# A change to a kernel

A Trainium2 kernel in raw Bass. Each change is traced through the code before it is run; then its result is given, and at the end why.

## The inputs

From the reference program:

~~~python
kernel_name = 'mk_recurrent_d4_jaxref_r8_e2b9bb'
~~~

The reference program's inputs, by name, type and shape:

~~~text
L0_attn_x: float32 [8, 256, 128]
L0_attn_qk_w: float32 [128, 256]
L0_attn_qk_b: float32 [256]
L0_attn_lepe_w: float32 [3, 128, 128]
L0_attn_lepe_b: float32 [128]
L0_ffn_in_proj_w: float32 [384, 128]
L0_ffn_in_proj_b: float32 [384]
L0_ffn_out_w: float32 [128, 128]
L0_ffn_out_b: float32 [128]
L0_ffn_ln1_g: float32 [128]
L0_ffn_ln1_b: float32 [128]
L0_ffn_router_w: float32 [8, 128]
L0_ffn_router_b: float32 [8]
L0_ffn_w1: float32 [8, 128, 128]
L0_ffn_b1: float32 [8, 128]
L0_ffn_w2: float32 [8, 128, 128]
L0_ffn_b2: float32 [8, 128]
L0_ffn_ln2_g: float32 [128]
L0_ffn_ln2_b: float32 [128]
L1_attn_ln_scale: float32 [128]
L1_attn_ln_bias: float32 [128]
L1_attn_W_hidden: float32 [128, 512]
L1_attn_b_hidden: float32 [512]
L1_attn_W_qk: float32 [128, 128]
L1_attn_b_qk: float32 [128]
L1_attn_os_weight: float32 [2, 128]
L1_attn_os_bias: float32 [2, 128]
L1_attn_W_out: float32 [256, 128]
L1_attn_b_out: float32 [128]
L1_ffn_Wr: float32 [128, 8]
L1_ffn_br: float32 [8]
L1_ffn_W1: float32 [8, 128, 512]
L1_ffn_b1: float32 [8, 512]
L1_ffn_W2: float32 [8, 512, 128]
L1_ffn_b2: float32 [8, 128]
L1_ffn_gamma: float32 [128]
L1_ffn_beta: float32 [128]
L1_ffn_token_mask: int32 [4, 256]
L2_attn_Wq: float32 [128, 128]
L2_attn_bq: float32 [128]
L2_attn_Wk: float32 [128, 128]
L2_attn_bk: float32 [128]
L2_attn_Wv: float32 [128, 128]
L2_attn_bv: float32 [128]
L2_ffn_wf: float32 [128, 128]
L2_ffn_uf: float32 [128, 128]
L2_ffn_bf: float32 [128]
L2_ffn_wi: float32 [128, 128]
L2_ffn_ui: float32 [128, 128]
L2_ffn_bi: float32 [128]
L2_ffn_wc: float32 [128, 128]
L2_ffn_uc: float32 [128, 128]
L2_ffn_bc: float32 [128]
L2_ffn_wo: float32 [128, 128]
L2_ffn_uo: float32 [128, 128]
L2_ffn_bo: float32 [128]
L2_ffn_in_c: float32 [128]
L3_attn_Wr: float32 [128, 2]
L3_attn_br: float32 [2]
L3_attn_step_bias: float32 [3]
L3_attn_ln1_g: float32 [128]
L3_attn_ln1_b: float32 [128]
L3_attn_ln2_g: float32 [128]
L3_attn_ln2_b: float32 [128]
L3_attn_ls1: float32 [128]
L3_attn_ls2: float32 [128]
L3_attn_Wqkv: float32 [128, 384]
L3_attn_Wout: float32 [128, 128]
L3_attn_Wgate: float32 [128, 128]
L3_attn_Win_ssm: float32 [128, 256]
L3_attn_conv_w: float32 [128, 1, 4]
L3_attn_conv_b: float32 [128]
L3_attn_Wout_ssm: float32 [128, 128]
L3_attn_Wg: float32 [128, 8]
L3_attn_W1: float32 [8, 128, 256]
L3_attn_W2: float32 [8, 256, 128]
L3_attn_W3: float32 [8, 128, 256]
L3_ffn_norm_scale: float32 [128]
L3_ffn_gate_w: float32 [128, 8]
L3_ffn_gate_b: float32 [8]
L3_ffn_mlp1_w: float32 [8, 128, 512]
L3_ffn_mlp1_b: float32 [8, 512]
L3_ffn_mlp2_w: float32 [8, 256, 128]
L3_ffn_mlp2_b: float32 [8, 128]
~~~

## The kernel

This version passes the check below. Parts that the changes do not touch are left out, as marked.

~~~python
import numpy as np
import concourse.bass as bass
from concourse import mybir
from concourse.alu_op_type import AluOpType as ALU
F32 = mybir.dt.float32
BF16 = mybir.dt.bfloat16
I32 = mybir.dt.int32
ACT = mybir.ActivationFunctionType
AX = mybir.AxisListType.X
P = 128
C = 128
NB, NS = 8, 256
NT = NB * NS // P
TOK = NB * NS
E = 8
EPS = 1e-5
# ... lines 17 to 20 left out
class Mark:
    def __init__(self, total, sem, step):
        self.total, self.sem, self.step = total, sem, step
        self.base = total[0]
    def up(self):
        self.total[0] += 1
        return self.sem, self.step
    def at(self, k):
        return self.sem, (self.base + k + 1) * self.step
    def now(self):
        return self.sem, self.total[0] * self.step
# ... lines 32 to 39 left out
def later(lane, idle):
    for _ in range(idle):
# ... lines 42 to 53 left out
        self.at, n = {}, 0
# ... lines 55 to 114 left out
class Net:
    def __init__(self, nc, ins, out):
        self.nc, self.ins, self.out, self.signals, self.same = nc, ins, out, {}, {}
        for same in (SAME_PE, SAME_DVE, SAME_ACT, SAME_LOAD, SAME_POOL):
            for layer in same:
                for first, name in zip(max(same, key=lambda s: len(s.split())).split(), layer.split()):
                    self.same[name] = first
        sb = self.sbuf
        self.x = sb("x", [P, NT, C])
        self.xn = sb("xn", [P, NT, C])
        self.xT = sb("xT", [P, NB, NS + 2])
        self.s = sb("s", [P, NT, C])
        self.g = sb("g", [P, NT, C])
        self.t1_ids = sb("t1", [P, NT, C + 1])
        self.t1 = self.t1_ids[:, :, 0:C]
        self.tT = sb("tT", [P, TOK])
        self.work = sb("work", [P, 10496])
        self.c = Pack(CONSTS).on(sb("consts", [P, Pack(CONSTS).width]))
        w0, r0, w1, r1, w2, r2, w3, r3 = (Pack(f) for f in (W0, R0, W1, R1, W2, R2, W3, R3))
        wts = sb("weights", [P, max(w0.width + r0.width + w1.width + r1.width, w3.width + r3.width + TOK + NT)])
        self.w0, self.r0 = w0.on(wts, 0), r0.on(wts, w0.width)
        a = w0.width + r0.width
        self.w1, self.r1 = w1.on(wts, a), r1.on(wts, a + w1.width)
        self.w3, self.r3 = w3.on(wts, 0), r3.on(wts, w3.width)
        w2s = sb("weights2", [P, w2.width + r2.width])
        self.w2, self.r2 = w2.on(w2s, 0), r2.on(w2s, w2.width)
        a = w3.width + r3.width
        self.beyond = wts[:, a:a + TOK + NT]
        self.stats = sb("stats", [P, NT, 6])
        self.v = [sb(f"small{i}", [P, NT]) for i in range(15)]
        self.k8 = [sb(f"byexpert{i}", [P, NT, E]) for i in range(8)]
        self.e8 = [sb(f"experts{i}", [P, E]) for i in range(4)]
        self.routes = [(sb(f"idx{n}", [P, 4, NT], I32), sb(f"gates{n}", [P, 2, NT]), sb(f"expert_of{n}", [1, TILES], I32))
                       for n in range(2)]
        self.scrap = sb("scrap", [P, 1])
# ... lines 150 to 156 stand in the diff
        self.zero = sb("zero", [P, C + 1])
        self.bf16_ones = sb("bf16_ones", [P, 128])[:, :]
        self.expert_number = sb("expert_number", [1, TILES], I32)
        self.keep = sb("keep", [P, NT])
        self.back_to = sb("back_to", [P, 2 * TILES], I32)
        self.norm_factor = sb("norm_factor", [P, 4, NT])
        self.banks = nc.alloc_psum_tensor("banks", [P, 8 * 512], F32)
        dt = nc.dram_tensor
        tiles = (24, 1, 40, 40)
        self.xs = [dt(f"xs{n}", (t * P, C + (n != 1)), F32, kind="Internal").ap() for n, t in enumerate(tiles)]
        self.ys = [dt(f"ys{n}", (t * P, C), F32, kind="Internal").ap() for n, t in enumerate((16, 32, 32, 32))]
        self.rows = dt("rows", (TOK, C), F32, kind="Internal").ap()
        self.parts = [dt(f"{n}_parts", (3 * 8, NB, 16 * NS), BF16, kind="Internal").ap() for n in "qk"]
        self.D, self.A, self.G = self.sig("dve_step"), self.sig("act_step"), self.sig("pool_step")
    def sbuf(self, name, shape, dt=F32):
        return self.nc.alloc_sbuf_tensor(name, shape, dt)
    def sig(self, name, step=1):
        name = self.same.get(name, name)
        if name not in self.signals:
            self.signals[name] = ([0], self.nc.alloc_semaphore(f'{len(self.signals)}_{name}'))
        return Mark(*self.signals[name], step)
    def bank(self, i, n=512):
        return self.banks[:, i * 512:i * 512 + n]
    def xT_tile(self, t):
        return self.xT[:, t // 2, 1 + 128 * (t % 2):129 + 128 * (t % 2)]
    def run(self, *stages):
        weave(*[s.pe() for s in stages])
        weave(*[s.dve() for s in stages])
        weave(*[s.act() for s in stages])
        weave(*[s.pool() for s in stages])
        weave(*[s.sp() for s in stages])
class Stage:
    def __init__(self, n):
        self.n, self.c, nc = n, n.c, n.nc
        self.tensor, self.vector, self.scalar, self.gpsimd, self.sync = nc.tensor, nc.vector, nc.scalar, nc.gpsimd, nc.sync
        self.D, self.A, self.G = n.D, n.A, n.G
# ... lines 193 to 213 left out
        return later(self.stage.act(), self.idle)
    def pool(self):
        return self.stage.pool()
    def sp(self):
        return later(self.stage.sp(), self.idle)
class Start(Stage):
    def setup(self):
        n = self.n
        n.x_in = [n.sig(f"x_in{q}", 16) for q in range(4)]
        n.c_in, n.zeroed, n.edge = n.sig("consts_in", 16), n.sig("zeroed"), n.sig("edge")
        n.w_in = {w: n.sig(f"{w}_in", 16) for w in ("w0", "r0", "w1", "r1", "w2", "r2", "w3", "r3")}
        n.cleared = [n.sig(f"cleared{i}", 16) for i in range(4)]
    def load(self, name, pack, rows=False):
        dst, src = pack.tensor[:, pack.start:pack.start + pack.width], self.n.ins[name]
        self.sync.dma_start(dst, src.broadcast_to((P, pack.width)) if rows else src).then_inc(*self.n.w_in[name].up())
    def sp(self):
        n, sp = self.n, self.sync
        x = n.ins["x"].rearrange("(t p) c -> p t c", p=P)
        for q in range(4):
            sp.dma_start(n.x[:, 4 * q:4 * q + 4, :], x[:, 4 * q:4 * q + 4, :]).then_inc(*n.x_in[q].up())
        sp.dma_start(self.c.tensor[:, :], n.ins["consts"]).then_inc(*n.c_in.up())
        self.load("w0", n.w0)
        self.load("r0", n.r0, True)
        sp.wait_ge(*n.zeroed.at(0))
        for i, tiles in enumerate((24, 32, 40, 40)):
            sp.dma_start((n.ys if i == 1 else n.xs)[i].rearrange("(t p) c -> p t c", p=P),
                         grow(n.zero[:, 0:C + (i != 1)], tiles)).then_inc(*n.cleared[i].up())
        self.load("w1", n.w1)
        self.load("r1", n.r1, True)
        self.load("w2", n.w2)
        self.load("r2", n.r2, True)
        yield
    def pool(self):
        n, g = self.n, self.gpsimd
        g.memset(n.zero[:, 0:C], 0.0)
        g.memset(n.bf16_ones, float(np.array(0x3F803F80, np.uint32).view(np.float32)))
        g.memset(n.zero[:, C:C + 1], NOWHERE).then_inc(*n.zeroed.up())
        g.memset(n.scrap[:, :], 0.0)
        g.memset(n.xT[:, :, :], 0.0).then_inc(*n.edge.up())
        yield
class Load3(Start):
    def setup(self):
        pass
    def sp(self):
        n, sp = self.n, self.sync
        sp.wait_ge(*n.gate_made.at(3))
        self.load("w3", n.w3)
        self.load("r3", n.r3, True)
# ... lines 262 to 279 stand in the diff
        self.src, self.dst, self.source, self.gain, self.bias, self.free = src, dst, source, gain, bias, free
        super().__init__(n)
# ... lines 282 to 287 stand in the diff
            return self.gained_d.at(0) if t < 11 else self.gained_p.at(0)
        return self.rows_a.at(t // 3) if t % 3 == 2 else self.rows_d.at(t - t // 3)
    def tile(self, t):
        for s in self.source(t):
            self.vector.wait_ge(*s)
    def dve(self):
        n, v, D, st = self.n, self.vector, self.D, self.n.stats
        diff, both, q, var, rstd, nmr = (n.v[i][:, :] for i in range(6))
        for t in self.tiles:
            self.tile(t)
            v.bn_stats(st[:, t, :], self.src[:, t, :]).then_inc(*D.up())
            yield
        v.wait_ge(*D.now())
        v.tensor_tensor(diff, st[:, :, 1], st[:, :, 4], ALU.subtract).then_inc(*D.up())
        v.tensor_tensor(both, st[:, :, 1], st[:, :, 4], ALU.add)
        v.tensor_tensor(q, st[:, :, 2], st[:, :, 5], ALU.add)
        v.wait_ge(*D.now())
        v.tensor_tensor(diff, diff, diff, ALU.mult).then_inc(*D.up())
# ... lines 306 to 313 stand in the diff
        for s in self.free:
            v.wait_ge(*s)
        v.wait_ge(*self.factors.at(0))
        for t in range(NT):
            if t % 3 != 2:
                v.tensor_scalar(self.dst[:, t, :], self.src[:, t, :], rstd[:, t:t + 1], nmr[:, t:t + 1], ALU.mult,
                                ALU.add).then_inc(*self.rows_d.up())
                yield
        if self.gain is not None:
            d = self.dst[:, 0:11, :]
            v.wait_ge(*self.rows_d.at(10))
            v.wait_ge(*self.rows_a.at(4))
            v.tensor_tensor(d, d, grow(self.gain, 11), ALU.mult).then_inc(*D.up())
            v.wait_ge(*D.now())
            v.tensor_tensor(d, d, grow(self.bias, 11), ALU.add).then_inc(*self.gained_d.up())
        yield
# ... lines 330 to 335 stand in the diff
        for t in range(2, NT, 3):
            a.activation(self.dst[:, t, :], self.src[:, t, :], ACT.Identity, bias=nmr[:, t:t + 1],
                         scale=rstd[:, t:t + 1]).then_inc(*self.rows_a.up())
            yield
    def pool(self):
        if self.gain is not None:
            g, G, d = self.gpsimd, self.G, self.dst[:, 11:NT, :]
            g.wait_ge(*self.rows_d.at(10))
            g.wait_ge(*self.rows_a.at(4))
            g.tensor_tensor(d, d, grow(self.gain, NT - 11), ALU.mult).then_inc(*G.up())
            g.wait_ge(*G.now())
            g.tensor_tensor(d, d, grow(self.bias, NT - 11), ALU.add).then_inc(*self.gained_p.up())
        yield
class Norms(Stage):
    def __init__(self, n, once, twice, source):
        self.once, self.twice, self.source = once, twice, source
        super().__init__(n)
# ... lines 353 to 358 stand in the diff
        if self.once is not None:
            return self.rows_a.at(t)
        return self.rows_a.at(t // 3) if t % 3 == 2 else self.rows_d.at(t - t // 3)
    def late_done(self, t):
        return self.rows_a.at(NT // 3 + t)
    def factor(self, which, t):
        f = self.n.norm_factor
        return f[:, which, t:t + 1], f[:, 2 + which, t:t + 1]
    def on_dve(self, dst, which, t):
        rstd, nmr = self.factor(which, t)
        self.vector.tensor_scalar(dst[:, t, :], self.n.x[:, t, :], rstd, nmr, ALU.mult, ALU.add).then_inc(*self.rows_d.up())
    def on_act(self, dst, which, t):
        rstd, nmr = self.factor(which, t)
        self.scalar.activation(dst[:, t, :], self.n.x[:, t, :], ACT.Identity, bias=nmr, scale=rstd).then_inc(*self.rows_a.up())
    def late(self, t):
        self.on_act(self.n.xn, 0, t)
# ... lines 375 to 382 stand in the diff
            v.bn_stats(st[:, t, :], n.x[:, t, :]).then_inc(*D.up())
        yield
        v.wait_ge(*D.now())
        v.tensor_tensor(diff, st[:, :, 1], st[:, :, 4], ALU.subtract).then_inc(*D.up())
        v.tensor_tensor(both, st[:, :, 1], st[:, :, 4], ALU.add)
        v.tensor_tensor(q, st[:, :, 2], st[:, :, 5], ALU.add)
        v.wait_ge(*D.now())
        v.tensor_tensor(diff, diff, diff, ALU.mult).then_inc(*D.up())
        v.wait_ge(*D.now())
        v.tensor_scalar(q, q, 1.0 / C, EPS, ALU.mult, ALU.add).then_inc(*D.up())
# ... lines 393 to 400 stand in the diff
        yield
        v.wait_ge(*self.factors.at(0))
        for t in range(NT):
            if self.once is not None:
                self.on_dve(self.once, 0, t)
            elif t % 3 != 2:
# ... lines 407 to 412 stand in the diff
                self.on_act(self.twice, 1, t)
        yield
class Turn(Stage):
    def __init__(self, n, src, dst, source, gain=None, bias=None, free=(), banks=(0, 1, 2, 3), pe_free=(), by_dve=(0, 2)):
        self.src, self.dst, self.source, self.gain, self.bias = src, dst, source, gain, bias
        self.by_dve = () if gain is not None else by_dve
        self.free, self.use_banks, self.pe_free = free, banks, pe_free
        super().__init__(n)
    def setup(self):
        n = self.n
        self.turned, self.out_d, self.out_a = n.sig("turned"), n.sig("turned_out_d"), n.sig("turned_out_a")
    def done(self, q):
        if q in self.by_dve:
            return self.out_d.at(self.by_dve.index(q))
        return self.out_a.at([p for p in range(4) if p not in self.by_dve].index(q))
    def pe(self):
        n, pe = self.n, self.tensor
        for s in self.pe_free:
            pe.wait_ge(*s)
        for q in range(4):
            ps = n.bank(self.use_banks[q])
            for p in range(q):
                if self.use_banks[p] == self.use_banks[q]:
                    pe.wait_ge(*self.done(p))
            for r in range(4):
                pe.wait_ge(*self.source(4 * q + r))
                ins = pe.transpose(ps[:, r * 128:(r + 1) * 128], self.src[:, 4 * q + r, :], self.c["ident"])
            ins.then_inc(*self.turned.up())
            yield
    def shaped(self, q):
        d, ps = self.dst(q), self.n.bank(self.use_banks[q])
# ... lines 444 to 489 left out
class Router(Stage):
# ... lines 491 to 507 left out
    def dve_top2(self, lg):
        n, v, D = self.n, self.vector, self.D
        io, u, low, l2 = grow(self.c["iota8"], NT), n.k8[3][:, :, :], n.v[8][:, :], n.k8[4][:, :, :]
        cur = lg
        v.wait_ge(*self.lg.at(0))
        for i in range(2):
            m, oh = n.v[6 + i][:, :], n.k8[1 + i][:, :, :]
# ... lines 515 to 529 left out
    def dve_pair_softmax(self, w1, w2):
        n, v, D, t = self.n, self.vector, self.D, self.n.v[9][:, :]
# ... lines 532 to 537 left out
        v.reciprocal(w1, w1).then_inc(*D.up())
# ... lines 539 to 544 left out
    def pe_prefix(self, k, marks, bank):
        pe, ps = self.tensor, self.n.bank(bank)
        flat = marks[:, :, :].rearrange("p t e -> p (t e)")
        pe.wait_ge(*self.asked.at(k))
        pe.matmul(ps[:, 0:128], self.c["before"], flat, start=True, stop=True)
        pe.matmul(ps[:, 128:256], self.c["ones"], flat, start=True, stop=True).then_inc(*self.summed.up())
    def dve_prefix(self, k, out, bank):
        n, v, D, ps = self.n, self.vector, self.D, self.n.bank(bank)
        tot = n.k8[5][:, :, :].rearrange("p t e -> p (t e)")
        incl = n.k8[7][:, :, :].rearrange("p t e -> p (t e)")
# ... lines 555 to 564 left out
    def dve_place(self, oh, values, out):
        v, D, u = self.vector, self.D, self.n.k8[3][:, :, :]
# ... lines 567 to 570 left out
    def dve_slots(self, ohs, route, bank, pause=0):
        n, v, D = self.n, self.vector, self.D
        idx, gates, expert_of = n.routes[route]
        if len(ohs) == 2:
            v.wait_ge(*D.now())
            v.tensor_tensor(n.k8[4][:, :, :], ohs[0][:, :, :], ohs[1][:, :, :], ALU.add).then_inc(*self.asked.up())
        at = n.k8[6][:, :, :]
        for _ in range(pause):
            yield
        self.dve_prefix(0, at, bank)
        cnt = n.k8[7][:, :, :].rearrange("p t e -> p (t e)").rearrange("p (e t) -> p e t", t=NT)[:, :, NT - 1]
# ... lines 582 to 584 left out
        v.tensor_scalar(n.ei[:, :], n.ei[:, :], 7, 7, ALU.logical_shift_right, ALU.logical_shift_left).then_inc(*D.up())
# ... lines 586 to 603 left out
        v.tensor_scalar(expert_of[:, :], n.tile_n[:, :], float(E - 1), 128.0, ALU.min, ALU.mult).then_inc(*self.tiles.up())
        if self.numbered:
            v.tensor_scalar(n.expert_number[:, :], n.tile_n[:, :], float(E - 1), None, ALU.min).then_inc(*self.tiles.up())
class Dispatch(Stage):
# ... lines 608 to 615 left out
    def pool(self):
# ... lines 617 to 620 left out
        for k in range(NT * self.fan):
# ... lines 622 to 625 left out
            if k == NT and self.ids is not None:
                g.wait_ge(*self.sent.at(NT - 1))
                g.tensor_scalar(self.ids, self.ids, float(TOK), None, ALU.add).then_inc(*self.G.up())
# ... lines 629 to 653 left out
class Ready(Stage):
    def __init__(self, n, function):
        self.function = function
        super().__init__(n)
    def act(self):
        a, n = self.scalar, self.n
        a.wait_ge(*self.A.now())
        a.activation(n.scrap[:, :], n.scrap[:, :], self.function).then_inc(*self.A.up())
        yield
class TurnedGate(Stage):
# ... lines 664 to 666 left out
    def setup(self):
        n = self.n
        self.turned, self.silu, self.back, self.made = (n.sig(f"gate_{s}") for s in ("turned", "silu", "back", "made"))
        n.gate_made = self.made
    def done(self, t):
        return self.made.at(t // 4)
# ... lines 673 to 685 left out
    def act(self):
        n, a = self.n, self.scalar
        for q in range(4):
            a.wait_ge(*self.turned.at(q))
            a.activation(n.tT[:, q * 512:(q + 1) * 512], n.bank(q), ACT.Silu, bias=self.bias, scale=self.gain).then_inc(*self.silu.up())
        yield
    def dve(self):
        n, v, D = self.n, self.vector, self.D
        for q in range(5):
# ... lines 695 to 698 left out
            if q:
                v.wait_ge(D.sem, D.total[0] - (q < 4))
                x = n.x[:, 4 * q - 4:4 * q, :]
                v.tensor_tensor(x, x, n.g[:, 4 * q - 4:4 * q, :], ALU.add).then_inc(*self.made.up())
        yield
class Experts(Stage):
# ... lines 705 to 708 left out
        self.xs, self.ys, self.sources, self.w1, self.w2, self.route, self.before = xs, ys, sources, weights1, weights2, route, before
        super().__init__(n)
    RETURNS, gain, bias = 8, 1.0, 0.0
    def setup(self):
# ... lines 713 to 719 left out
        at = [0]
# ... lines 721 to 723 left out
        self.rows, self.hT, self.hm, self.ha, self.at_ = ([part(w) for _ in range(4)]
                                                          for w in (C + 1, C, self.F, self.F, self.F))
        self.yb = [part(C) for _ in range(self.RETURNS)]
# ... lines 727 to 796 left out
    def act(self):
# ... lines 798 to 813 left out
        if self.A.total[0]:
            a.wait_ge(*self.A.now())
        a.activation(self.n.scrap[:, :], self.n.scrap[:, :], self.BUSY).then_inc(*self.A.up())
# ... lines 817 to 875 left out
class GeluExperts(Experts):
# ... lines 877 to 939 left out
    def act(self):
# ... lines 941 to 952 left out
        a.wait_ge(*self.A.now())
        a.activation(self.n.scrap[:, :], self.n.scrap[:, :], self.BUSY).then_inc(*self.A.up())
# ... lines 955 to 987 left out
class FullExperts(Stage):
# ... lines 989 to 992 left out
    def setup(self):
# ... lines 994 to 998 left out
        w, flat = n.work, [a[:, :, :].rearrange("p t c -> p (t c)") for a in (n.g, n.t1_ids)]
        self.rows = [flat[k // NT][:, k % NT * 128:k % NT * 128 + 128] for k in range(20)]
# ... lines 1001 to 1010 left out
        at = 0
# ... lines 1012 to 1049 left out
    def act(self):
# ... lines 1051 to 1053 left out
        if self.A.total[0]:
            a.wait_ge(*self.A.now())
        a.activation(n.scrap[:, :], n.scrap[:, :], ACT.Gelu).then_inc(*self.A.up())
# ... lines 1057 to 1064 left out
    def dve(self):
# ... lines 1066 to 1076 left out
        for e in range(E + 1):
            turned(e + 1)
            if e:
# ... lines 1080 to 1082 left out
                for r, (k, p, last, _) in enumerate(self.answers(m)):
# ... lines 1084 to 1101 left out
class HeadsAttention(Stage):
    PROJ = (("k", 0), ("k", 1), ("q", 0), ("k", 2), ("k", 3), ("q", 1), ("q", 2), ("q", 3))
    def setup(self):
        n = self.n
        (self.proj, self.v_mm, self.used, self.out_d, self.made_d, self.shifted, self.soft, self.out_a, self.vals, self.exped, self.ctx,
         self.made_p, self.based) = (n.sig(f"mha_{s}") for s in (
             "projected", "v_mm", "used", "q_out", "made", "shifted", "softmax", "k_out", "values", "exp", "context",
# ... lines 1109 to 1121 left out
    def made(self, k):
        before = sum(self.pooled(i) for i in range(k))
# ... lines 1124 to 1135 left out
    def pe(self):
# ... lines 1137 to 1150 left out
        for k in range(32):
            prod = self.prods[k % 6]
            pe.wait_ge(*self.made(k))
# ... lines 1154 to 1170 left out
    def make(self, eng, k, made):
# ... lines 1172 to 1180 left out
        eng.tensor_tensor(*self.product(k)).then_inc(*made.up())
    def dve(self):
        n, v, D = self.n, self.vector, self.D
# ... lines 1184 to 1195 left out
        for g in range(2):
# ... lines 1197 to 1206 left out
            v.reciprocal(self.sm, self.sm).then_inc(*D.up())
# ... lines 1208 to 1211 left out
    def act(self):
# ... lines 1213 to 1223 left out
        for g in range(2):
            a.wait_ge(*self.shifted.at(g))
            a.activation(self.sc[g], self.sc[g], ACT.Exp, scale=float(np.float32(8.0) ** np.float32(-0.5))).then_inc(*self.exped.up())
# ... lines 1227 to 1244 left out
class LinearFeatures(Stage):
# ... lines 1246 to 1248 left out
    def setup(self):
# ... lines 1250 to 1252 left out
        at = [3600]
# ... lines 1254 to 1256 left out
        self.e, self.r, self.uek, self.rotk = ([part(512) for _ in range(2)] for _ in range(4))
# ... lines 1258 to 1321 left out
        n, v, D, c = self.n, self.vector, self.D, self.c
# ... lines 1323 to 1392 left out
class LinearRows(Stage):
# ... lines 1394 to 1418 left out
    def dve(self):
        n, v, D = self.n, self.vector, self.D
        heads = lambda a: a.rearrange("p (r h e) -> p r h e", r=4, e=16)
        rows = lambda a: a.rearrange("p (r c) -> p r c", c=C)
        for _ in range(4):
            yield
        for j in range(4):
# ... lines 1426 to 1428 left out
            v.reciprocal(self.zz, self.zz).then_inc(*D.up())
# ... lines 1430 to 1435 left out
            for _ in range(5):
# ... lines 1437 to 1459 left out
class Route0(Router):
# ... lines 1461 to 1464 left out
    def pe(self):
        n = self.n
        self.pe_logits(lambda t: n.tT[:, t * 128:(t + 1) * 128], n.w0["router"], self.free + [self.turn.done(q) for q in range(4)], 4)
        self.pe_prefix(0, n.k8[1], 5)
        yield
    def dve(self):
        n, v, D = self.n, self.vector, self.D
        lg, io, oh = n.k8[0][:, :, :], grow(self.c["iota8"], NT), n.k8[1][:, :, :]
# ... lines 1473 to 1476 left out
        self.dve_place(n.k8[2][:, :, :], io, i2)
# ... lines 1478 to 1483 left out
        yield from self.dve_slots([n.k8[1]], 0, 5)
# ... lines 1485 to 1489 left out
        n, v, D = self.n, self.vector, self.D
# ... lines 1491 to 1499 left out
class SumNorm(Norm):
    def tile(self, t):
        n, v, D = self.n, self.vector, self.D
        for s in self.source(t):
            v.wait_ge(*s)
        v.tensor_tensor(n.t1[:, t, :], n.t1[:, t, :], n.g[:, t, :], ALU.add).then_inc(*D.up())
        v.wait_ge(*D.now())
def layer0(n):
    n.run(Start(n))
    n.norm0 = Norm(n, n.x, n.xn, lambda t: [n.x_in[t // 4].at(0)])
    n.run(n.norm0)
    n.turn = Turn(n, n.xn, lambda q: n.xT[:, 2 * q:2 * q + 2, 1:1 + NS], n.norm0.done, free=[n.edge.at(0)], pe_free=[n.c_in.at(0)])
    n.run(n.turn)
    heads = HeadsAttention(n)
    n.run(heads)
    out = HeadsOut(n, heads)
    norm = Norm(n, n.t1, n.t1, lambda t: [out.added.at(t)])
    n.run(out, norm)
    conv = LocalConv(n, out)
    n.run(conv)
    n.turn = Turn(n, n.t1, lambda q: n.tT[:, q * 512:(q + 1) * 512], norm.done, n.w0["ln1_g"], n.w0["ln1_b"], free=[out.mm.at(NT - 1)])
    n.run(n.turn)
    route = Route0(n, [conv.s.at(1)])
    n.run(route)
    sent = Dispatch(n, "0", n.t1_ids, n.xs[0], 0, 1, [n.cleared[0].at(0), route.placed.at(0)], ids=n.t1_ids[:, :, C])
    features = LinearFeatures(n, route.asked.at(0))
    n.run(sent, features)
    experts = GeluExperts(n, n.xs[0], n.ys[0], [sent.done(), route.tiles.at(1), features.kv.at(3)], n.w0["w1"], n.w0["w2"], n.w0["b1"],
                          n.r0["b2"], n.w0["ln1_g"], n.w0["ln1_b"], 0)
    experts.turn_banks, experts.y_banks, experts.mid_bank = (2,), (7,), 3
    rows = LinearRows(n, features, conv)
    gained = GainRows(n, sent)
# ... lines 1532 to 1540 stand in the diff
class SquaredAttention(Stage):
    def __init__(self, n, lane, batches, late):
        self.lane, self.batches, self.late = lane, batches, late
        super().__init__(n)
    def setup(self):
        n, lane = self.n, self.lane
        (self.gate_mm, self.v_mm, self.qk_mm, self.v, self.v_silu, self.qk, self.k, self.gate, self.scores, self.relu, self.a, self.av, self.gated,
         self.out_mm, self.rows) = (n.sig(f"square{lane}_{s}") for s in (
             "gate_mm", "v_mm", "qk_mm", "v", "v_silu", "qk", "k", "gate", "scores", "relu", "a", "av", "gated", "out_mm", "rows"))
        wk = n.work[:, 2816 * lane:2816 * lane + 2816]
        self.vb, self.uT = wk[:, 0:512], wk[:, 512:1024]
        self.qkb, self.qT, self.kk = wk[:, 1024:1280], wk[:, 1280:1536], wk[:, 1536:1792]
        self.ab, self.ogT = wk[:, 1792:2304], wk[:, 2304:2816]
        self.banks = [n.bank(3 * lane + i) for i in range(3)]
    def done(self):
        return self.rows.at(len(self.batches) - 1)
    def pe(self):
        return later(self.pe_steps(), self.late)
    def dve(self):
        return later(self.dve_steps(), self.late)
    def act(self):
        return later(self.act_steps(), self.late)
    def pe_steps(self):
        n, pe, w1 = self.n, self.tensor, self.n.w1
        b0, b1, b2 = self.banks
        for q in range(4):
            pe.wait_ge(*n.inner.done(q))
        for i, b in enumerate(self.batches):
            tT = n.tT[:, b * NS:(b + 1) * NS]
            if i:
                pe.wait_ge(*self.rows.at(i - 1))
            pe.matmul(b2[:, 0:NS], w1["qk"], tT, start=True, stop=True).then_inc(*self.qk_mm.up())
# ... lines 1573 to 1599 left out
    def act_steps(self):
        a, w1 = self.scalar, self.n.w1
        b0, b1, b2 = self.banks
        for i, b in enumerate(self.batches):
# ... lines 1604 to 1606 left out
            a.activation(self.qkb, b2[:, 0:NS], ACT.Silu, bias=w1["qk_b"]).then_inc(*self.qk.up())
# ... lines 1608 to 1613 left out
            for f in range(2):
                ins = a.activation(self.uT[:, f * NS:(f + 1) * NS], b0[:, f * NS:(f + 1) * NS], ACT.Silu, bias=w1["gate_b"][:, f:f + 1])
# ... lines 1616 to 1622 left out
            a.activation(self.vb, self.vb, ACT.Silu).then_inc(*self.v_silu.up())
# ... lines 1624 to 1650 left out
class RowMap(Stage):
# ... lines 1652 to 1655 left out
    def setup(self):
        n, T = self.n, 2 * NT
        self.tiles, self.rows, self.slots, self.mm, self.made = (n.sig(f"map_{s}") for s in ("tiles", "rows", "slots", "mm", "made"))
        flat, t1 = n.work[:, 6656:8704], n.t1_ids[:, :, :].rearrange("p t c -> p (t c)")
        self.low = flat.bitcast(BF16).rearrange("p (k s) -> p k s", k=T)
        self.hit = t1[:, 0:T * self.TILES // 2].bitcast(BF16).rearrange("p (k n) -> p k n", k=T)
        both = t1[:, 384:384 + T * self.TILES].bitcast(BF16).rearrange("p (k x n) -> p k x n", k=T, x=2)
        self.both, self.flat = both, t1[:, 384:384 + T * self.TILES].bitcast(BF16)
        self.ints, self.floats = t1[:, 1152:1216].bitcast(I32), t1[:, 1216:1280]
# ... lines 1665 to 1667 left out
    def pe(self):
# ... lines 1669 to 1671 left out
        for k in range(2 * NT):
            if k % 8 == 0:
                pe.wait_ge(*self.slots.at(k // 8))
            ins = pe.matmul(n.bank(6, 2 * self.TILES), self.low[:, k, :], self.flat[:, 2 * k * self.TILES:2 * (k + 1) * self.TILES], start=(k == 0),
# ... lines 1676 to 1683 left out
    def dve(self):
        n, v, D, T, N = self.n, self.vector, self.D, 2 * NT, self.TILES
# ... lines 1686 to 1688 left out
        v.tensor_scalar(self.ints[:, 0:T], idx, 7, None, ALU.logical_shift_right).then_inc(*D.up())
# ... lines 1690 to 1711 left out
        v.tensor_scalar(self.row, self.to, TOK - 1, None, ALU.bitwise_and).then_inc(*self.made.up())
        yield
class Route1(Router):
    CAP = (TOK * 5 + 4 * E - 1) // (4 * E)
    def setup(self):
# ... lines 1717 to 1725 left out
        (self.base, self.cand, self.step) = (w[:, 9984 + i:9985 + i].bitcast(I32) for i in range(3))
        self.count, self.hit = (w[:, 9988 + i:9989 + i] for i in range(2))
        self.two, self.thr16 = w[:, 9992:9994].bitcast(I32), w[:, 9994:10010].bitcast(I32)
    def spread(self, t):
        return self.n.t1[:, t:t + 8, :].rearrange("p t (e m) -> p t e m", m=16)
    def pe(self):
# ... lines 1732 to 1757 left out
        self.pe_prefix(1, n.k8[4], 6)
        yield from later(self.map.pe(), 3)
    def act(self):
# ... lines 1761 to 1767 left out
        a.activation(self.spread(8), n.k8[0][:, 8:16, :].unsqueeze(3).broadcast_to((P, 8, E, 16)), ACT.Copy).then_inc(*self.spread_a.up())
# ... lines 1769 to 1774 left out
    def dve(self):
        n, v, D, c, CAP = self.n, self.vector, self.D, self.c, self.CAP
        idx, gates, _ = n.routes[0]
        g, oh = [gates[:, 0, :], gates[:, 1, :]], [n.k8[1][:, :, :], n.k8[2][:, :, :]]
        val, u, thr = n.k8[0][:, :, :], n.k8[3][:, :, :], n.ei[:, :]
# ... lines 1780 to 1796 left out
        v.tensor_copy(self.spread(0), n.k8[0][:, 0:8, :].unsqueeze(3).broadcast_to((P, 8, E, 16))).then_inc(*self.spread_d.up())
# ... lines 1798 to 1806 left out
        for s in range(8):
# ... lines 1808 to 1814 left out
            v.tensor_scalar(self.hit, self.count, float(CAP), None, ALU.is_ge).then_inc(*self.reached.up())
            yield
            v.wait_ge(*self.counted.at(s))
            v.tensor_scalar(step if s else base, n.bank(7, 1), float(16 ** (7 - s)), None, ALU.mult).then_inc(*D.up())
# ... lines 1819 to 1823 left out
        v.tensor_scalar(self.two[:, 0:1], base, 16, None, ALU.logical_shift_right).then_inc(*D.up())
# ... lines 1825 to 1835 left out
        over, tie, both = n.k8[4][:, :, :], n.tie[:, :, :], n.chosen[:, :, :]
# ... lines 1837 to 1846 left out
        v.tensor_scalar(part2, n.bank(7, E), -1.0, float(CAP), ALU.mult, ALU.add)
        rank = n.k8[6][:, :, :]
# ... lines 1849 to 1880 left out
        yield
class WeightedNorm(Norm):
    def tile(self, t):
        n, v, D = self.n, self.vector, self.D
        g = [n.routes[0][1][:, i, t:t + 1] for i in range(2)]
        for s in self.source(t):
            v.wait_ge(*s)
        v.scalar_tensor_tensor(out=n.t1[:, t, :], in0=n.t1[:, t, :], scalar=g[0], in1=n.xn[:, t, :], op0=ALU.mult,
                               op1=ALU.add).then_inc(*D.up())
        v.wait_ge(*D.now())
        v.scalar_tensor_tensor(out=n.t1[:, t, :], in0=n.g[:, t, :], scalar=g[1], in1=n.t1[:, t, :], op0=ALU.mult,
                               op1=ALU.add).then_inc(*D.up())
        v.wait_ge(*D.now())
def normed(n, before):
    norm = Norm(n, n.x, n.xn, lambda t: [before.done(t)])
    n.run(norm)
    n.turn = Turn(n, n.xn, lambda q: n.xT[:, 2 * q:2 * q + 2, 1:1 + NS], norm.done)
    n.run(n.turn)
    return norm
def layer1(n, before):
    norms = Norms(n, n.xn, n.t1, lambda t: [before.done(t)])
    n.run(norms)
    n.turn = Turn(n, n.xn, lambda q: n.xT[:, 2 * q:2 * q + 2, 1:1 + NS], norms.once_done, banks=(4, 5, 6, 7), by_dve=(0, 1, 2, 3))
    n.run(n.turn)
    n.inner = Turn(n, n.t1, lambda q: n.tT[:, q * 512:(q + 1) * 512], norms.twice_done, n.w1["ln_g"], n.w1["ln_b"])
    n.run(n.inner)
    kept = KeepRows(n, [norms.once_done(NT - 1)])
    n.run(kept)
    route = Route1(n)
    lanes = [SquaredAttention(n, lane, range(lane, NB, 2), lane) for lane in range(2)]
    n.run(route, *lanes)
    experts = FullExperts(n, n.ys[1], [lane.done() for lane in lanes], [n.cleared[1].at(0), kept.kept.at(0), route.map.made.at(0)], route.map)
# ... lines 1913 to 1921 stand in the diff
class RotaryAttention(Stage):
    def __init__(self, n, lane, batches):
        self.lane, self.batches = lane, batches
        super().__init__(n)
    def setup(self):
        n, lane = self.n, self.lane
        (self.qk_mm, self.v_mm, self.qk, self.vv, self.scores, self.max, self.exp, self.p_t, self.pT, self.rcp, self.out_mm,
         self.rows) = (n.sig(f"rotary{lane}_{s}") for s in ("qk_mm", "v_mm", "qk", "v", "scores", "max", "exp", "p_turned", "pT",
                                                             "reciprocal", "out_mm", "rows"))
        wk = n.work[:, 512 + 2304 * lane:512 + 2304 * (lane + 1)]
        self.qT, self.kT, self.vb = wk[:, 0:256], wk[:, 256:512], wk[:, 512:768]
        self.pr, self.pTb, self.st = wk[:, 768:1280], wk[:, 1280:1792], wk[:, 1792:1800]
        self.banks = [n.bank(2 * lane), n.bank(2 * lane + 1)]
    def done(self):
        return self.rows.at(len(self.batches) - 1)
    def pe(self):
        n, pe, w2 = self.n, self.tensor, self.n.w2
        b0, b1 = self.banks
        for q in range(4):
            pe.wait_ge(*n.turn.done(q))
        pe.wait_ge(*n.rotated.at(0))
        for i, b in enumerate(self.batches):
            X = n.xT[:, b, 1:1 + NS]
            if i:
                pe.wait_ge(*self.rows.at(i - 1))
            pe.matmul(b0[:, 0:NS], n.work[:, 0:128], X, start=True, stop=True)
            pe.matmul(b0[:, NS:2 * NS], n.work[:, 128:256], X, start=True, stop=True).then_inc(*self.qk_mm.up())
            for r in range(2):
                ins = pe.matmul(b1[:, r * 128:(r + 1) * 128], n.xT_tile(2 * b + r), w2["wv"], start=True, stop=True)
            ins.then_inc(*self.v_mm.up())
            yield
            pe.wait_ge(*self.qk.at(i))
# ... lines 1954 to 1972 left out
    def dve(self):
        n, v, D, st = self.n, self.vector, self.D, self.st
        b0, b1 = self.banks
        for i, b in enumerate(self.batches):
# ... lines 1977 to 1991 left out
            v.reciprocal(st[:, 6:8], st[:, 4:6]).then_inc(*self.rcp.up())
# ... lines 1993 to 2033 left out
class Recurrence(Stage):
# ... lines 2035 to 2037 left out
    def setup(self):
        n = self.n
        self.gate_mm, self.gates, self.state, self.out_mm, self.half, self.y, self.z, self.gT, self.back, self.made = (
            n.sig(f"recurrence_{s}") for s in ("gate_mm", "gates", "state", "out_mm", "half", "y", "z", "added", "back", "made"))
# ... lines 2042 to 2090 left out
    def done(self, t):
        return self.made.at(t // 4)
# ... lines 2093 to 2109 left out
    def dve(self):
        n, v, D = self.n, self.vector, self.D
# ... lines 2112 to 2128 left out
        for k in range(8):
# ... lines 2130 to 2133 left out
            for q in ((0,), (1,), (2,), (), (), (3,))[k - 2] if k >= 2 else ():
# ... lines 2135 to 2140 left out
                v.scalar_tensor_tensor(out=x, in0=g, scalar=0.5, in1=x, op0=ALU.mult, op1=ALU.add).then_inc(*self.made.up())
# ... lines 2142 to 2154 left out
    recurrence.after = [before.done(0), before.done(NT - 1)]
# ... lines 2156 to 2161 left out
    fill.after = [recurrence.done(NT - 1)]
# ... lines 2163 to 2236 left out
        v, D, mp, m = self.vector, self.D, self.mparts[half], self.n.bank(bank)[0:16, 0:128]
# ... lines 2238 to 2337 left out
class HeadFill(Stage):
    def sp(self):
# ... lines 2340 to 2342 left out
        sp.wait_ge(*n.zeroed.at(0))
# ... lines 2344 to 2358 left out
class FirstMaxima(Stage):
# ... lines 2360 to 2377 left out
    def sp(self):
        for _ in range(2):
# ... lines 2380 to 2383 left out
class ConvWeights(Stage):
    def setup(self):
        n = self.n
        self.made = n.sig("gates3_edge")
        self.taps = [n.xn[:, m, :] for m in range(4)]
        self.gate_w = n.e8[3][:, :]
    def pool(self):
# ... lines 2391 to 2395 left out
        for m in range(4):
            g.tensor_tensor(self.taps[m], n.w3["ssm"][:, 0:128], n.r3["conv_w"][:, 128 * m:128 * m + 128], ALU.mult).then_inc(*self.made.up())
        g.tensor_scalar(self.gate_w, n.w3["gate_w"], n.w3["norm"], None, ALU.mult).then_inc(*self.made.up())
        for w in ("ssm_out", "attn_out"):
            g.tensor_tensor(n.w3[w], n.w3[w], n.r3["ls1"], ALU.mult).then_inc(*self.made.up())
        yield
class Gates3(Stage):
    def setup(self):
# ... lines 2404 to 2410 left out
        flat = n.xn[:, :, :].rearrange("p t c -> p (t c)")
        self.sgb, self.zb, self.xcb = (flat[:, 512 * i:512 * i + 512] for i in (1, 2, 3))
    def pe(self):
# ... lines 2414 to 2422 left out
        pe.wait_ge(*n.conv.made.at(3))
        for j in range(4):
# ... lines 2425 to 2438 left out
            pe.wait_ge(*n.conv.made.at(6))
# ... lines 2440 to 2479 left out
        n, v, D, w3, r3 = self.n, self.vector, self.D, self.n.w3, self.n.r3
# ... lines 2481 to 2516 left out
class RouteFfn(Router):
# ... lines 2518 to 2523 left out
    def pe(self):
        n = self.n
        yield
        n_in = [n.inner.plain_done(q) for q in range(4)] + [n.conv.made.at(4)]
# ... lines 2528 to 2530 left out
        self.pe_prefix(0, n.k8[4], 0)
# ... lines 2532 to 2542 left out
    def dve(self):
        n, v, D, r3 = self.n, self.vector, self.D, self.n.r3
        lg = n.k8[0][:, :, :]
# ... lines 2546 to 2551 left out
        yield from self.dve_slots([n.k8[1], n.k8[2]], 1, 0, 2)
class HeadsSoftmax(Stage):
# ... lines 2554 to 2617 left out
    def dve(self):
# ... lines 2619 to 2622 left out
        for s in range(128 + 9):
# ... lines 2624 to 2629 left out
            if m >= 0 and m % 8 == 7 and m < 128:
# ... lines 2631 to 2633 left out
                v.reciprocal(dn, s4[:, :, :, :, 8]).then_inc(*self.D.up())
# ... lines 2635 to 2652 left out
    def act(self):
# ... lines 2654 to 2656 left out
        a.wait_ge(*self.A.now())
        a.activation(n.scrap[:, :], n.scrap[:, :], ACT.Exp).then_inc(*self.A.up())
        for s in range(128 + 9):
            if s < 128:
# ... lines 2661 to 2663 left out
                a.activation(h.PT[s % 8], bank(2 + s % 3), ACT.Exp, scale=float(np.float32(8.0) ** np.float32(-0.5))).then_inc(*h.exp.up())
# ... lines 2665 to 2680 left out
    def pool(self):
# ... lines 2682 to 2686 left out
        def some(k):
            for _ in range(k):
# ... lines 2689 to 2720 left out
class Blend(Stage):
# ... lines 2722 to 2724 left out
    def setup(self):
        n = self.n
        self.based, self.gated, self.made, self.gated_d, self.made_d = (
            n.sig(f"blend_{s}") for s in ("based", "gated", "made", "gated_d", "d"))
    def done(self, t):
        return self.made.at(t // 2) if t < 14 else self.made_d.at(t - 14)
# ... lines 2731 to 2734 left out
    def rows(self, b):
# ... lines 2736 to 2743 left out
        g.tensor_tensor(s_, s_, t_, ALU.add).then_inc(*self.made.up())
# ... lines 2745 to 2760 left out
class Route3(Router):
# ... lines 2762 to 2764 left out
    def pe(self):
        n = self.n
        self.pe_logits(lambda t: n.tT[:, t * 128:(t + 1) * 128], n.w3["router"], [n.turn.done(q) for q in range(4)], 4)
        self.pe_prefix(0, n.k8[4], 6)
        yield
    def act(self):
        n, a = self.n, self.scalar
        lg, p2 = n.k8[0][:, :, :], n.v[1][:, :]
# ... lines 2773 to 2777 left out
    def dve(self):
        n, v, D = self.n, self.vector, self.D
        lg, gates = n.k8[0][:, :, :], n.routes[0][1]
# ... lines 2781 to 2788 left out
        v.reciprocal(Z, Z).then_inc(*D.up())
# ... lines 2790 to 2796 left out
        v.reciprocal(sm, sm).then_inc(*D.up())
# ... lines 2798 to 2800 left out
        yield from self.dve_slots([n.k8[1], n.k8[2]], 0, 6)
class FfnExperts(Experts):
    F, NF, TILES, BUSY, RETURNS = 512, 2, 39, ACT.Silu, 24
# ... lines 2804 to 2819 left out
    def act_mid(self, n):
# ... lines 2821 to 2824 left out
        a.activation(self.ha[u][:, 256:512], self.hm[u][:, 0:256], ACT.Silu, scale=self.ALPHA).then_inc(*self.mid.up())
# ... lines 2826 to 2836 left out
class SiluExperts(Experts):
    F, NF, TILES, BUSY, RETURNS = 512, 2, 39, ACT.Silu, 24
# ... lines 2839 to 2842 left out
    def act_mid(self, n):
# ... lines 2844 to 2847 left out
        a.activation(self.hm[u][:, 0:256], self.n.bank(2 + u, 256), ACT.Silu).then_inc(*self.mid.up())
# ... lines 2849 to 2856 left out
class FfnGate(Stage):
# ... lines 2858 to 2863 left out
    def dve(self):
        n, v, D = self.n, self.vector, self.D
        gates = n.routes[1][1]
        for _ in range(self.idle):
# ... lines 2868 to 2895 left out
    def act(self):
        n, a = self.n, self.scalar
        for _ in range(self.idle):
            yield
        for q in range(4):
            for _ in range(4):
                yield
            a.wait_ge(*self.ffn.at(4 * q + 3))
            a.activation(n.g[:, 4 * q:4 * q + 4, :], n.g[:, 4 * q:4 * q + 4, :], ACT.Silu).then_inc(*self.silu.up())
            yield
class Ending(Stage):
# ... lines 2907 to 2909 left out
    def setup(self):
        n = self.n
        self.first, self.made = n.sig("end_first"), n.sig("end_rows")
# ... lines 2913 to 2919 left out
    def dve(self):
        n, v, D = self.n, self.vector, self.D
        gate = n.routes[0][1][:, 1, :]
        for q in range(4):
# ... lines 2924 to 2931 left out
            v.tensor_tensor(a(n.x), a(n.x), a(n.t1), ALU.add).then_inc(*self.made.up())
            yield
    def sp(self):
        n, sp = self.n, self.sync
        for q in range(4):
            sp.wait_ge(*self.made.at(q))
# ... lines 2938 to 2980 left out
    before = layer0(n)
    before = layer1(n, before)
    n.run(Load3(n))
    before = layer2(n, before)
# ... lines 2985 to 3019 left out
def lay_out(a):
# ... lines 3021 to 3024 left out
    A, B = g("L0_attn_"), g("L0_ffn_")
    o["w0"] = packed(W0, {
        "q": A("qk_w")[:, :C][:, even_first], "k": A("qk_w")[:, C:][:, even_first],
        "lepe": T(A("lepe_w"), (1, 0, 2)).reshape(C, 384), "qkv": B("in_proj_w").T, "out": B("out_w").T,
        "router": B("router_w").T, "q_b": A("qk_b")[:C][even_first][:, None], "k_b": A("qk_b")[C:][even_first][:, None],
# ... lines 3030 to 3033 left out
    o["r0"] = packed(R0, {"lepe_b": A("lepe_b"), "out_b": B("out_b"), "ln1_g": B("ln1_g"),
                          "ln1_b": B("ln1_b"), "router_b": B("router_b"),
                          "b2": B("b2")})
    A, B = g("L1_attn_"), g("L1_ffn_")
    o["w1"] = packed(W1, {
        "hidden": A("W_hidden"), "qk": A("W_qk"), "out": T(A("W_out").reshape(2, C, C), (1, 0, 2)).reshape(C, 256),
        "router": B("Wr"), "ln_g": A("ln_scale")[:, None], "ln_b": A("ln_bias")[:, None], "qk_b": A("b_qk")[:, None],
        "b1": T(B("b1").reshape(E, 4, C), (2, 0, 1)).reshape(C, 32), "osw": A("os_weight").T, "gate_b": A("b_hidden")[256:].reshape(2, C).T, "gamma": B("gamma")[:, None], "beta": B("beta")[:, None], "osb": A("os_bias").T, "w1": T(B("W1"), (1, 0, 2)).reshape(C, 4096),
        "w2": T(B("W2").reshape(E, 4, C, C), (2, 0, 1, 3)).reshape(C, 4096)})
    o["r1"] = packed(R1, {"hidden_b": A("b_hidden"), "out_b": A("b_out"), "router_b": B("br"), "b2": B("b2")})
    A, B = g("L2_attn_"), g("L2_ffn_")
    o["w2"] = packed(W2, {
        "wq": A("Wq"), "wk": A("Wk"), "wv": A("Wv").T, "wf": B("wf").T, "wi": B("wi").T, "wc": B("wc").T,
        "uf": B("uf").T, "ui": B("ui").T, "uc": B("uc").T, "wo": B("wo").T, "uo": B("uo").T,
        "bq": A("bq")[:, None], "bk": A("bk")[:, None], "bf": B("bf")[:, None], "bi": B("bi")[:, None],
        "bc": B("bc")[:, None], "bo": B("bo")[:, None], "c0": B("in_c")[:, None]})
    o["r2"] = packed(R2, {"bv": A("bv")})
    A, B = g("L3_attn_"), g("L3_ffn_")
    qkv = A("Wqkv")
    w13 = np.stack([T(A("W1"), (1, 0, 2)), T(A("W3"), (1, 0, 2))], axis=2).reshape(C, 4096)
    halves = np.r_[0:512:2, 1:512:2]
    o["w3"] = packed(W3, {
        "q": qkv[:, 0:C], "k": qkv[:, C:2 * C], "v": qkv[:, 2 * C:], "gate": A("Wgate"),
        "ssm": A("Win_ssm"), "ssm_out": A("Wout_ssm"), "attn_out": A("Wout"), "halt": A("Wr"), "router": A("Wg"),
        "gate_w": B("gate_w"), "ln_g": A("ln1_g")[:, None], "ln_b": A("ln1_b")[:, None],
        "norm": B("norm_scale")[:, None], "ln2_g": A("ln2_g")[:, None], "ln2_b": A("ln2_b")[:, None], "conv_b": A("conv_b")[:, None], "w13": w13,
        "w2": T(A("W2").reshape(E, 2, C, C), (2, 0, 1, 3)).reshape(C, 2048),
        "mlp1": T(B("mlp1_w")[:, :, halves], (1, 0, 2)).reshape(C, 4096),
        "mlp2": T(B("mlp2_w").reshape(E, 2, C, C), (2, 0, 1, 3)).reshape(C, 2048)})
    o["r3"] = packed(R3, {"ls1": A("ls1"), "ls2": A("ls2"),
                          "halt_b": A("br"), "step_b": A("step_bias"), "conv_w": A("conv_w").reshape(C, 4).T, "gate_b": B("gate_b"),
# ... lines 3065 to 3076 left out
~~~

## The check

Each version is built for the chip and then run in the instruction-level simulator with its race detector on. The run must end, and the outputs must be finite and agree with the reference within bounds. A version can fail by a data race, a semaphore race, a deadlock, NaN or inf, wrong values, a read of memory that it has not written, or a refusal by the build. The simulator fills memory that was never written with NaN and refuses most reads of bytes that still belong to an earlier tile. The race detector takes semaphore waits and drains, with what follows from them, as order. Queue order serves between TensorE's matmuls and transposes, except in the row-tile case below; on another engine it does not order a compute instruction's write after an earlier compute instruction's read, whatever the distance. It also counts as data races, when nothing orders them, two engines on one PSUM bank and 32-partition quadrant, reads included; two matmuls from different row tiles of one tiling mode into one bank and quadrant; and two Pool instructions in which different Q7 cores both read or both write the same 16 partitions, the cores being counted from each operand's start partition. A wait on an engine's compute instruction covers its earlier compute instructions. Most reads of SBUF or PSUM bytes last written under another tensor's name are refused, padding included.

## Change 1, to the kernel above

~~~diff
--- before.py
+++ after.py
@@ -150,7 +150,6 @@
         self.tile_f = sb("tile_f", [1, TILES, E])
         self.tile_n = sb("tile_n", [1, TILES])
         self.ei = sb("ei", [P, E], I32)
-        self.vi = sb("vi", [P, NT], I32)
         self.digits = sb("digits", [P, 8], I32)
         self.tie = sb("tie", [P, NT, E])
         self.chosen = sb("chosen", [P, NT, E])
@@ -262,18 +261,22 @@
         yield
     def pool(self):
         yield
-def rsqrt_steps(v, D, out, var, t, vi):
+def rsqrt_steps(v, D, out, var, t, root):
+    v.wait_ge(*root)
+    v.reciprocal(out, out).then_inc(*D.up())
     v.wait_ge(*D.now())
-    v.tensor_scalar(vi, var.bitcast(I32), 1, None, ALU.logical_shift_right).then_inc(*D.up())
+    v.tensor_tensor(t, out, out, ALU.mult).then_inc(*D.up())
     v.wait_ge(*D.now())
-    v.tensor_scalar(out.bitcast(I32), vi, -1.0, float(0x5F3759DF), ALU.mult, ALU.add).then_inc(*D.up())
-    for _ in range(3):
-        v.wait_ge(*D.now())
-        v.tensor_tensor(t, out, out, ALU.mult).then_inc(*D.up())
-        v.wait_ge(*D.now())
-        v.scalar_tensor_tensor(out=t, in0=t, scalar=-0.5, in1=var, op0=ALU.mult, op1=ALU.mult).then_inc(*D.up())
-        v.wait_ge(*D.now())
-        v.scalar_tensor_tensor(out=out, in0=t, scalar=1.5, in1=out, op0=ALU.add, op1=ALU.mult).then_inc(*D.up())
+    v.scalar_tensor_tensor(out=t, in0=t, scalar=-0.5, in1=var, op0=ALU.mult, op1=ALU.mult).then_inc(*D.up())
+    v.wait_ge(*D.now())
+    v.scalar_tensor_tensor(out=out, in0=t, scalar=1.5, in1=out, op0=ALU.add, op1=ALU.mult).then_inc(*D.up())
+def act_root(n, out, var, made, root):
+    a = n.nc.scalar
+    if n.A.total[0]:
+        a.wait_ge(*n.A.now())
+    a.activation(n.scrap[:, :], n.scrap[:, :], ACT.Sqrt).then_inc(*n.A.up())
+    a.wait_ge(*made)
+    a.activation(out, var, ACT.Sqrt).then_inc(*root.up())
 class Norm(Stage):
     tiles = range(NT)
     def __init__(self, n, src, dst, source, gain=None, bias=None, free=()):
@@ -282,6 +285,7 @@
     def setup(self):
         n = self.n
         self.factors, self.rows_d, self.rows_a = n.sig("norm_factors"), n.sig("norm_rows_d"), n.sig("norm_rows_a")
+        self.variance, self.root = n.sig("norm_variance"), n.sig("norm_root")
         self.gained_d, self.gained_p = n.sig("norm_gained_d"), n.sig("norm_gained_p")
     def done(self, t):
         if self.gain is not None:
@@ -306,8 +310,8 @@
         v.wait_ge(*D.now())
         v.tensor_scalar(q, q, 1.0 / C, EPS, ALU.mult, ALU.add).then_inc(*D.up())
         v.wait_ge(*D.now())
-        v.scalar_tensor_tensor(out=var, in0=diff, scalar=0.25, in1=q, op0=ALU.mult, op1=ALU.add).then_inc(*D.up())
-        rsqrt_steps(v, D, rstd, var, n.v[10][:, :], n.vi[:, :])
+        v.scalar_tensor_tensor(out=var, in0=diff, scalar=0.25, in1=q, op0=ALU.mult, op1=ALU.add).then_inc(*self.variance.up())
+        rsqrt_steps(v, D, rstd, var, n.v[10][:, :], self.root.at(0))
         v.wait_ge(*D.now())
         v.scalar_tensor_tensor(out=nmr, in0=both, scalar=-0.5, in1=rstd, op0=ALU.mult, op1=ALU.mult).then_inc(*self.factors.up())
         yield
@@ -330,6 +334,8 @@
     def act(self):
         n, a = self.n, self.scalar
         rstd, nmr = n.v[4], n.v[5]
+        act_root(n, rstd[:, :], n.v[3][:, :], self.variance.at(0), self.root)
+        yield
         for s in self.free:
             a.wait_ge(*s)
         a.wait_ge(*self.factors.at(0))
@@ -353,6 +359,9 @@
     def setup(self):
         n = self.n
         self.factors, self.rows_d, self.rows_a = n.sig("norm_factors"), n.sig("norm_rows_d"), n.sig("norm_rows_a")
+        self.variance, self.root = n.sig("norm_variance"), n.sig("norm_root")
+        flat = [n.k8[i][:, 0:4, :].rearrange("p t e -> p (t e)") for i in (5, 6)]
+        self.var, self.scratch, self.rstd = flat[0], flat[1], n.norm_factor[:, 0:2, :].rearrange("p k t -> p (k t)")
     def once_done(self, t):
         return self.rows_d.at(t)
     def twice_done(self, t):
@@ -375,8 +384,7 @@
     def dve(self):
         n, v, D, st = self.n, self.vector, self.D, self.n.stats
         diff, both, q = (n.v[i][:, :] for i in range(3))
-        flat = [n.k8[i][:, 0:4, :].rearrange("p t e -> p (t e)") for i in (5, 6, 7)]
-        var, f = flat[0], n.norm_factor
+        var, f = self.var, n.norm_factor
         for t in range(NT):
             for s in self.source(t):
                 v.wait_ge(*s)
@@ -393,8 +401,8 @@
         v.wait_ge(*D.now())
         v.scalar_tensor_tensor(out=var[:, 0:NT], in0=diff, scalar=0.25, in1=q, op0=ALU.mult, op1=ALU.add).then_inc(*D.up())
         v.wait_ge(*D.now())
-        v.tensor_scalar(var[:, NT:2 * NT], var[:, 0:NT], 1.0 + EPS, -EPS, ALU.mult, ALU.add).then_inc(*D.up())
-        rsqrt_steps(v, D, f[:, 0:2, :].rearrange("p k t -> p (k t)"), var, flat[1], flat[2].bitcast(I32))
+        v.tensor_scalar(var[:, NT:2 * NT], var[:, 0:NT], 1.0 + EPS, -EPS, ALU.mult, ALU.add).then_inc(*self.variance.up())
+        rsqrt_steps(v, D, self.rstd, var, self.scratch, self.root.at(0))
         v.wait_ge(*D.now())
         v.scalar_tensor_tensor(out=f[:, 2:4, :], in0=grow(both, 2), scalar=-0.5, in1=f[:, 0:2, :], op0=ALU.mult,
                                op1=ALU.mult).then_inc(*self.factors.up())
@@ -407,6 +415,8 @@
                 self.on_dve(self.twice, 1, t)
         yield
     def act(self):
+        act_root(self.n, self.rstd, self.var, self.variance.at(0), self.root)
+        yield
         self.scalar.wait_ge(*self.factors.at(0))
         for t in range(NT):
             if self.once is not None or t % 3 == 2:
@@ -1532,9 +1542,9 @@
     n.run(experts, rows, gained)
     got = Back(n, [n.g], n.ys[0], experts.done() + [rows.done()], "first")
     n.run(got)
-    n.run(Ready(n, ACT.Silu))
     norm = SumNorm(n, n.t1, n.g, lambda t: [got.done(t)])
     n.run(norm)
+    n.run(Ready(n, ACT.Silu))
     gate = TurnedGate(n, norm.done, n.w0["ln2_g"], n.w0["ln2_b"])
     n.run(gate)
     return gate
@@ -1913,9 +1923,9 @@
     n.run(experts)
     got = Back(n, [n.t1, n.g], n.ys[1], experts.done(), "full")
     n.run(got)
-    n.run(Ready(n, ACT.Silu))
     norm = WeightedNorm(n, n.t1, n.g, lambda t: [got.done(t)])
     n.run(norm)
+    n.run(Ready(n, ACT.Silu))
     gate = TurnedGate(n, norm.done, n.w1["gamma"], n.w1["beta"])
     n.run(gate)
     return gate
~~~

### Trace

1. The diff, hunk by hunk.
- `self.vi`, an SBUF tensor of [128, 16] int32, goes.
- `rsqrt_steps` takes `root` in place of `vi`. The bit trick and three Newton rounds become a wait on `root`, a `reciprocal` in place, and one Newton round.
- `act_root` is new. On ScalarE it does a Sqrt over `n.scrap` that counts on `n.A`, then a wait on `made`, then a Sqrt from `var` into `out` that counts on `root`.
- `Norm.setup` and `Norms.setup` gain the semaphores `norm_variance` and `norm_root`. `Norms` also names `var`, `scratch` and `rstd` over `k8[5]`, `k8[6]` and `norm_factor[:, 0:2]`.
- Both `dve` bodies make the last variance write count on `variance`, not on `D`.
- Both `act` bodies begin with `act_root` and a `yield`.
- `layer0` and `layer1` move `Ready(n, ACT.Silu)` from before the norm to after it.

2. The handshake in `Norm`. VectorE writes `var` (`n.v[3]`) with `.then_inc(*self.variance.up())`. ScalarE runs `a.wait_ge(*made)` with `self.variance.at(0)`, reads `n.v[3]`, writes `n.v[4]` and raises `root`. VectorE runs `v.wait_ge(*root)` before `v.reciprocal(out, out)`. The tuple `diff, both, q, var, rstd, nmr` takes `n.v[0]` to `n.v[5]`, so index 3 is `var` and 4 is `rstd` on both engines. Is VectorE's later read of `var` still ordered after its own write, now that `D` no longer counts it? `root` follows `variance`, which follows that write, so it is.

3. The counts. For `norm0` the base of each new mark is 0, so `at(0)` is 1 and one `up()` reaches it. For the second norm, `Norm(n, n.t1, ...)` is built after `n.run(n.norm0)`, so its base is 1 and `at(0)` is 2. Only one increment can bring each value, and no two instructions raise one mark out of order.

4. The new Newton round. With r = 1/sqrt(var), `t` = r², then -0.5·r²·var, then (t + 1.5)·r. That is the right correction and leaves r close to exact. Each of the three steps after the reciprocal follows `v.wait_ge(*D.now())`, and each earlier write counts on `D`. The caller's own `D.now()` covers the last write of `out` before `nmr`. The skill's loose Sqrt budget (the ScalarE page: 65536 ULP budgeted, 58 measured in [1,2)) is absorbed by that round. Values are no concern here.

5. Does the ScalarE write of `n.v[4]` overtake readers from an earlier norm? VectorE's readers precede its variance write, and the wait on that write covers them. ScalarE's own earlier row activations read `scale=rstd[:, t:t + 1]`, and queue order does not order a write after them. For the second norm, `norm0`'s rows go through `pe.wait_ge(*self.source(4 * q + r))` in `Turn`, whose result feeds attention and then `out.added`, which VectorE waits on before `bn_stats`. The shape of that path orders them, though its inner lines are left out.

6. Could the early ScalarE wait lock the queue when `HeadsOut` and `Norm` are woven? Before the change `Norm.act` also blocked, on `self.factors.at(0)`, ahead of any `yield`. The wait on `variance` stands at that same place and needs no more of ScalarE than `factors` did. What VectorE then wants is `root`, which the very next ScalarE instruction gives. No cycle shows.

7. The first new ScalarE instruction, on its first call. The lines are
`if n.A.total[0]:` / `a.wait_ge(*n.A.now())` / `a.activation(n.scrap[:, :], n.scrap[:, :], ACT.Sqrt)`.
In `layer0` the order is `n.run(Start(n))`, then `n.norm0`. `Start` as printed has `setup`, `load`, `sp` and `pool`, and no `act`. Nothing printed has raised `act_step` yet, so `A.total[0]` is 0 and the guard leaves the wait out. Who writes `n.scrap` first? `Start.pool`: `g.memset(n.scrap[:, :], 0.0)`, the fourth Pool memset, with no increment of its own. The next memset raises `n.edge`, which would cover it.

8. Does anything make ScalarE wait on `n.edge` before that activation? The printed use is `free=[n.edge.at(0)]` in the first `Turn`, which runs after `norm0`. `act_root` waits on `made` only after the scrap activation, and `made` comes from VectorE, whose `bn_stats` wait only on `n.x_in`. So nothing orders ScalarE's read and write of `n.scrap` with Pool's memset of the same 4 bytes on 128 partitions. The architecture page of the Trainium skill says that the engines run in parallel and synchronize only through semaphores, and calls unsynchronized concurrent access to one memory a hazard.

9. Was this covered before? The older scrap users, `Ready` and the busy activations in the experts among them, stand after `Turn`, with its wait on `edge`. The change brings the first scrap access ahead of that wait. On the likely schedule ScalarE gets there while Pool is still on its first memsets, so it also reads bytes that hold NaN. Neither `var` nor `out` is touched by that read.

10. `Norms` in `layer1`. `self.rstd` covers 32 elements of `norm_factor`, `self.var` 32 of `k8[5]`, and `scratch` 32 of `k8[6]`, so the shapes agree. `A` is above zero by then, so the scrap activation there waits on the earlier one. `variance` is raised by the write of the second half, after a wait on `D` that covers the first. This closes.

11. Moving `Ready`. `a.wait_ge(*self.A.now())` follows the increment in `act_root`, so scrap stays ordered between ScalarE instructions. Any use of `n.vi` or the old `rsqrt_steps` signature in left-out lines cannot be seen.

12. Weighing. The norm arithmetic, the handshake and the counts hold. What stands is the first `act_root`: ScalarE reads and writes `n.scrap` with no order against Pool's memset. It is unordered on every schedule, so a data race is forecast. The NaN read of unwritten scrap is the second view of the same fault and depends on timing.

Verdict before the run: it fails with a data race (chance of passing: 7 in 100).

### Result

The version failed with a data race.

~~~text
RaceCondition: Single-core race (core 0)
WRITE(scrap) without proper synchronization with prior op WRITE(scrap) which is Activation instruction #1, but this WRITE is only synchronized with Activation instructions through #0.
Prior Instruction I-134 : ACT Activation out=[dt.float32@scrap_set:[[1, 128], [1, 1]]] in=[dt.float32@scrap_set:[[1, 128], [1, 1]], 0, 1, 0] func=ActivationFunctionType.Sqrt  update:S[1_act_step]++1
Current Instruction I-52 :  PL Memset out=[dt.float32@scrap_set:[[1, 128], [1, 1]]] mode=Const constant=0 
~~~

## Trying a fix

Steps 7 and 8 found it: I-134, the Sqrt raising `act_step` to 1, writes `scrap` unordered against Pool's memset I-52, which the detector reached second. The first `act_root` needs a wait; moving the memset ahead of the `zeroed` increment lets that earlier mark serve.

~~~diff
--- before.py
+++ after.py
@@ -247,6 +247,6 @@
         g.memset(n.zero[:, 0:C], 0.0)
         g.memset(n.bf16_ones, float(np.array(0x3F803F80, np.uint32).view(np.float32)))
+        g.memset(n.scrap[:, :], 0.0)
         g.memset(n.zero[:, C:C + 1], NOWHERE).then_inc(*n.zeroed.up())
-        g.memset(n.scrap[:, :], 0.0)
         g.memset(n.xT[:, :, :], 0.0).then_inc(*n.edge.up())
         yield
@@ -275,4 +275,6 @@
     if n.A.total[0]:
         a.wait_ge(*n.A.now())
+    else:
+        a.wait_ge(*n.zeroed.at(0))
     a.activation(n.scrap[:, :], n.scrap[:, :], ACT.Sqrt).then_inc(*n.A.up())
     a.wait_ge(*made)
~~~

A wait on an engine's compute instruction covers its earlier compute instructions, so `zeroed` at 1 now covers the `scrap` memset, and every later scrap access follows through `A`. Pool waits for nothing before that increment, so no cycle can form, and no count changes. The remaining risk is a second race that the first one hid, such as ScalarE's new writes of `n.v[4]` or `norm_factor` against earlier readers in left-out lines; the printed waits seem to order them. Chance of passing: 86 in 100.

The patched version passed the check.

The run confirms that the wait on `zeroed`, with the scrap memset ahead of that increment, cures the race, and that no second fault shows; the patched version was not run on a chip. The change is kept whole. The first Sqrt now waits for four Pool memsets, and the `zeroed` increment comes after one more than before. The two hunks were tested only together.

## Why change 1 failed

The rule that decides is the check's own: the race detector takes semaphore waits and drains, with what follows from them, as order, and the start of a kernel gives none between ScalarE and Pool. On a chip the race is real, but scrap feeds only further scrap activations in the printed lines, so a wrong output from it is unlikely (not run). Before the change the printed scrap users came after the first `Turn`, which has `free=[n.edge.at(0)]`.

The trace in hindsight. Steps 7 and 8 decided it, and both hold. Step 5 rested on left-out lines for the path from attention to `out.added`, and step 11 left other uses of `n.vi` open; the patched version, which also lacks `vi`, closes both as far as the check goes. Step 9 offered the read of unwritten scrap as the likely schedule; the message does show the activation before the memset. The patched version removes that as well, since scrap is then written before the wait is met.

To carry over. When a change moves the first use of a shared scratch buffer earlier, or guards its wait by a running count, evaluate the guard at the first call and find the wait that covers the buffer's initial memset.
